# A change to a kernel

A Trainium2 kernel in raw Bass. Each change is traced through the code before it is run; then its result is given, and at the end why.

## The inputs

From the reference program:

~~~python
kernel_name = 'mk_adj_resnorm_d1_adj_r2_3b2b76'
_drawn_inputs = setup_inputs
def setup_inputs(seed: int=0):
    np.random.seed(seed)
    _w = jnp.asarray
    def _rec_inputs():
        import jax
        import jax.numpy as jnp
        _gk = jax.random.key(seed)
        x = -0.0002422 + 1 * jax.random.normal(jax.random.fold_in(_gk, 1), (128, 64, 512), jnp.float32)
        _a = jax.random.bernoulli(jax.random.fold_in(_gk, 2), 0.125, (128, 64, 64))
        _a = jnp.logical_or(_a, jnp.swapaxes(_a, -1, -2))
        _a = jnp.logical_or(_a, jnp.eye(64, dtype=bool))
        adj = _a.astype(jnp.int32)
        return (x, adj)
    x, adj = _rec_inputs()
    def _L0_gnn_setup():
        import jax, jax.numpy as jnp
        import numpy as np
        IN_DIM = 512
        OUT_DIM = 512
        BATCH = 128
        NUM_OBJS = 100
        key = jax.random.key(seed)
        k1, k2, k3, k4, k5 = jax.random.split(key, 5)
        stdv = 1.0 / np.sqrt(OUT_DIM)
        feature = jax.random.normal(k1, (BATCH, NUM_OBJS, IN_DIM), dtype=jnp.float32)
        graph = jax.random.randint(k2, (BATCH, NUM_OBJS, NUM_OBJS), 0, 2, dtype=jnp.int32)
        weight = jax.random.uniform(k3, (IN_DIM, OUT_DIM), dtype=jnp.float32, minval=-stdv, maxval=stdv)
        wq = jax.random.uniform(k4, (IN_DIM, OUT_DIM), dtype=jnp.float32, minval=-stdv, maxval=stdv)
        wk = jax.random.uniform(k5, (IN_DIM, OUT_DIM), dtype=jnp.float32, minval=-stdv, maxval=stdv)
        return {'feature': feature, 'graph': graph, 'weight': weight, 'wq': wq, 'wk': wk}
    _L0_gnn_all = _L0_gnn_setup()
    _L0_gnn_in = {k: v for k, v in _L0_gnn_all.items() if k in ('weight', 'wq', 'wk')}
    del _L0_gnn_all
    return {'x': x, 'adj': adj, 'L0_gnn_weight': _L0_gnn_in['weight'], 'L0_gnn_wq': _L0_gnn_in['wq'], 'L0_gnn_wk': _L0_gnn_in['wk']}
def setup_inputs(seed=0):
    import zlib
    import numpy as np
    out = dict(_drawn_inputs(seed))
    spreads = {}
    factors = {}
    for name, (base, spread) in spreads.items():
        noise = np.random.default_rng([zlib.crc32(name.encode()), seed]).standard_normal(out[name].shape)
        drawn = base * np.exp(spread * noise) if base else spread * noise
        out[name] = jnp.asarray(drawn.astype(out[name].dtype))
    for name, factor in factors.items():
        out[name] = (out[name] * factor).astype(out[name].dtype)
    return out
~~~

## The kernel

This version passes the check below. Parts that the changes do not touch are left out, as marked.

~~~python
from contextlib import ExitStack
import concourse.bass as bass
from concourse import mybir
ALU = mybir.AluOpType
ACT = mybir.ActivationFunctionType
AX_X = mybir.AxisListType.X
F32 = mybir.dt.float32
F32R = mybir.dt.float32r
I32 = mybir.dt.int32
P = 128
Q = 32
EPS = 1e-5
HIGH, LOW = 0, 1
def gnn_layer(nc: bass.Bass, x, adj, weight, wq, wk, out):
    B, N, D = x.shape
    C = D // P
    R = 4
    TB = P // N
    GB = R * TB
    ROWS = R * P
    G = B // GB
    H = C // 2
    W = D // 2
    assert D == 512 and N == 64 and B % (2 * GB) == 0 and ROWS == D and P // Q == C
    x_rows = x.rearrange("(g r b) n d -> g (b n) r d", r=R, b=TB)
    out_rows = out.rearrange("(g r b) n d -> g (b n) r d", r=R, b=TB)
    x_cols = x.rearrange("(g b) (k a) (q f) -> g q a (b k) f", b=GB, a=Q, f=P)
    wk_cols = wk.rearrange("(t j a) (q f) -> j q a t f", j=C, a=Q, f=P)
    w_rows = weight.rearrange("(q b e) d -> q e b d", q=C, e=Q)
    wq_rows = wq.rearrange("(j p) d -> p j d", p=P)
    adj_blocks = adj.rearrange("(r t) (k a) (h c) -> t h k a r c", t=TB, a=Q, c=Q)
    with ExitStack() as ctx:
# ... lines 33 to 36 left out
        w_split = sb("w_split", [P, C, 2, D], F32R)
        m_split = sb("m_split", [P, 7, H, 2, W], F32R)
        xT = sb("xT", [P, 2, C, 2, ROWS], F32R)
        zT = sb("zT", [P, C, 2, ROWS], F32R)
        t_raw = sb("t_raw", [P, 4, H, W])
        t_split = sb("t_split", [P, 4, H, 2, W], F32R)
# ... lines 43 to 45 left out
        x_sb = sb("x_sb", [P, 2, R, D])
        x_quads = sb("x_quads", [P, ROWS // Q, P])
        halfT = sb("halfT", [P, 2, H, ROWS])
        w_raw = x_sb[:, 1]
        wq_raw = x_sb[:, 0]
        wk_quads = t_raw[:].rearrange("p i k n -> p (i k n)").rearrange("p (k f) -> p k f", f=P)
        t_first = x_sb[:, 0].rearrange("p i (k n) -> p i k n", n=W)
# ... lines 53 to 57 left out
        adj_sb = sb("adj_sb", [P, G * R, N], I32)
# ... lines 59 to 78 left out
        x_quads_loaded, adj_loaded = sem("x_quads_loaded"), sem("adj_loaded")
        x_tile1_loaded, x_tiles23_loaded, x_tile0_loaded = sem("x_tile1_loaded"), sem("x_tiles23_loaded"), sem("x_tile0_loaded")
        w_loaded = [sem(f"w_loaded{h}") for h in range(2)]
# ... lines 82 to 84 left out
        tile_turned, tile_high, tile_low = sem("tile_turned"), sem("tile_high"), sem("tile_low")
        wq_turned, wq_high, wq_low = sem("wq_turned"), sem("wq_high"), sem("wq_low")
        wk_turned, wk_high, wk_low = sem("wk_turned"), sem("wk_high"), sem("wk_low")
        x_loaded = [sem("x_loaded0"), sem("x_loaded1")]
        stored = [sem("stored0"), sem("stored1")]
        blocks_cleared = sem("blocks_cleared")
        constants_ready = sem("constants_ready")
        turned = sem("turned")
        turned_high, turned_low = sem("turned_high"), sem("turned_low")
        w_high, w_low = sem("w_high"), sem("w_low")
        w_low_pool = sem("w_low_pool")
        m_ready, m_high, m_low = sem("m_ready"), sem("m_high"), sem("m_low")
        z_done, z_kept, z_added = sem("z_done"), sem("z_kept"), sem("z_added")
        z_high, z_low, z_low_pool = sem("z_high"), sem("z_low"), sem("z_low_pool")
        t_added, t_high, t_low = sem("t_added"), sem("t_high"), sem("t_low")
        m_kept = sem("m_kept")
        m_added, m_sums_high, m_sums_low = sem("m_added"), sem("m_sums_high"), sem("m_sums_low")
        v_ready, v_high, v_low = sem("v_ready"), sem("v_high"), sem("v_low")
        logits_ready = sem("logits_ready")
# ... lines 104 to 111 left out
        stats_ready, moments_ready = sem("stats_ready"), sem("moments_ready")
# ... lines 113 to 115 left out
        def halves_before(g):
            return 2 * g - 2
# ... lines 118 to 126 left out
        def z_place(k, g, first):
            return 7 * g + (FIRST_Z_ORDER if first else Z_ORDER).index(k) + 1
        def z_block(s, J, n):
            return zT[:, J * H:(J + 1) * H, s, n * W:(n + 1) * W]
        def two_rows(flat):
            return flat.rearrange("p (j n) -> p j n", n=W)
        FIRST_UNITS = ((1, 0), (1, 1), (2, 0), (2, 1), (3, 0), (3, 1), (1, 2), (2, 2), (3, 2), (1, 3), (2, 3), (3, 3))
        TURN_WQ_AFTER = (3, 2)
        END_BANKS = (attended[0], attended[1], product[0], product[1], attended[0])
        END = R - 1
        END_V_BANKS = (product[3], product[2])
        HALF_ROWS = (slice(0, D // 2), slice(D // 2, D))
        m_banks = [raw_logits[:, 0:2].rearrange("p r s n -> p (r s n)"),
                   raw_logits[:, 2:4].rearrange("p r s n -> p (r s n)"), attended[0][:], attended[1][:]]
        def load_tiles(queue, quadrants, first, last, loaded):
# ... lines 142 to 156 stand in the diff
            return wqT[:, :, s].rearrange("p b (k q a) -> p b k q a", k=C, q=C)[:, :, :, j]
        def steps(engine, step):
            step(0, 0, 0, first=True)
            with engine.Fori(0, (G - 2) // 2) as i:
                step(2 * i + 1, i, 1)
                step(2 * i + 2, i + 1, 0)
            step(G - 1, (G - 1) // 2, 1, last=True)
        block = ctx.enter_context(nc.Block())
        @block.sync
        def _(sp):
            def load_quads(dst, src, loaded):
                for q in range(C):
                    sp.dma_start(dst[q * Q:(q + 1) * Q], src[q]).then_inc(loaded, 16)
# ... lines 170 to 175 stand in the diff
                sp.dma_start(wq_raw[:, h * H:(h + 1) * H], wq_rows[:, h * H:(h + 1) * H]).then_inc(wq_loaded[h], 16)
            for j in M_ORDER[1:]:
                load_quads(wk_quads[:, C * j:C * j + C], wk_cols[j], wk_loaded[j])
            for t in range(TB):
                for h in range(N // Q):
# ... lines 181 to 206 stand in the diff
                else:
                    sp.wait_ge(normalised_end, 1)
                sp.dma_start(out_rows[G - 1, :, r], x_sb[:, 1, r]).then_inc(stored[1], 16)
            sp.wait_ge(stored[0], 16 * (1 + G // 2))
            sp.wait_ge(stored[1], 16 * (G // 2 + R))
        @block.tensor
        def _(pe):
            def split_product(bank, stationary, moving, chunks=range(C), starts=True, last=C - 1, goes_on=False):
                for c in chunks:
                    for s, t in ((HIGH, HIGH), (HIGH, LOW), (LOW, HIGH)):
                        mm = nc.tensor.matmul(bank, stationary(c, s), moving(c, t),
                                              start=(starts and c == 0 and s == t), stop=(c == last and s == LOW),
                                              skip_group_check=goes_on)
                return mm
            def right(k, slot, kk, t):
                if k in RIGHT_SUM:
                    return t_split[:, RIGHT_SUM[k], kk, t, :]
                c = kk if k == 1 else H + kk
                n = 1 if k == 3 else 0
                return xT[:, slot, c, t, n * W:(n + 1) * W]
            def z_product(g, slot, k):
                if k in RIGHT_SUM:
                    pe.wait_ge(t_low, 4 * g + RIGHT_SUM[k] + 1)
                for j in range(H):
                    mm = split_product(product[Z_BANK[k]][:, j * W:(j + 1) * W],
                                       lambda c, s: m_split[:, LEFT[k], c, s, j * P:(j + 1) * P],
                                       lambda c, s: right(k, slot, c, s), chunks=range(H), starts=k in (1, 2, 5) and j == 0,
                                       last=H - 1, goes_on=True)
                mm.then_inc(z_done, 1)
            def v_tile(slot, r, banks=V_BANK):
# ... lines 237 to 245 stand in the diff
                                         start=(c == 0), stop=False)
                        mm = nc.tensor.matmul(raw_logits[:, r, HIGH], zT[:, c, LOW, rows],
                                              xT[:, slot, c, HIGH, rows], start=False, stop=(c == C - 1))
                mm.then_inc(logits_ready, 1)
            def v_end_half(h):
                split_product(END_V_BANKS[h][:, HALF_ROWS[h]], lambda c, s: xT[:, 1, c, s, END * P:(END + 1) * P],
                              lambda c, s: w_split[:, c, s, HALF_ROWS[h]]).then_inc(v_ready, 1)
            def attend_end(r, n, cols=slice(0, D)):
                pe.wait_ge(v_low, R * (G - 1) + n)
                if n == R + 1:
                    pe.wait_ge(residual_added, R * (G - 1) + 1)
                if r == 0:
                    pe.wait_ge(blocks_high, 2 * G)
                    pe.wait_ge(blocks_low, 2 * G)
# ... lines 260 to 275 left out
            def turn_wq(j):
                pe.wait_ge(wq_loaded[j // H], 16)
                for b in range(C):
                    mm = nc.tensor.transpose(m_banks[j][:, b * P:(b + 1) * P],
                                             wq_raw[:, j].rearrange("p (o b) -> p b o", b=C)[:, b], identity[:])
# ... lines 281 to 287 left out
            for r, c in FIRST_UNITS:
                if c == 0:
                    pe.wait_ge(tile_low, r)
                if c < H:
                    pe.wait_ge(w_low, c + 1)
                else:
                    pe.wait_ge(w_low_pool, c - H + 1)
                mm = split_product(product[V_BANK[r]][:], lambda c, s: xT[:, 0, c, s, r * P:(r + 1) * P],
                                   lambda c, s: w_split[:, c, s, :], chunks=[c])
                if c == C - 1:
                    mm.then_inc(v_ready, 1)
                if (r, c) == TURN_WQ_AFTER:
                    pe.wait_ge(identity_ready, 2)
                    for j in range(C):
                        turn_wq(j)
            pe.wait_ge(wq_low, C)
            for n, j in enumerate(M_ORDER):
# ... lines 305 to 307 left out
            pe.wait_ge(tile_low, R)
            def first_z():
                def v_half(h):
                    if h == 0:
                        pe.wait_ge(v_low, R - 1)
                    return split_product(product[FIRST_V_BANK[0]][:], lambda c, s: xT[:, 0, c, s, 0:P],
                                         lambda c, s: w_split[:, c, s, :], chunks=range(h * H, (h + 1) * H))
# ... lines 315 to 326 left out
                v_half(1).then_inc(v_ready, 1)
# ... lines 328 to 331 left out
            def step(g, half, slot, first=False, last=False):
                if first:
                    first_z()
                    logits_of(g, slot)
                    pe.wait_ge(v_low, R)
                    return
                pe.wait_ge(turned_low, halves_before(g) + 2)
                pe.wait_ge(v_low, R * g - R + 1)
                z_product(g, slot, 2)
                pe.wait_ge(v_low, R * g - R + 2)
                z_product(g, slot, 1)
                pe.wait_ge(v_low, R * g - R + 3)
                z_product(g, slot, 5)
                pe.wait_ge(z_kept, 3 * g + 1)
                z_product(g, slot, 6)
                for r in (0, 1):
                    attend(g - 1, r)
                pe.wait_ge(z_kept, 3 * g + 2)
                z_product(g, slot, 7)
                for r in (2, 3):
                    attend(g - 1, r)
                pe.wait_ge(z_kept, 3 * g + 3)
                z_product(g, slot, 4)
                pe.wait_ge(z_added, 3 * g + 2)
                z_product(g, slot, 3)
                if last:
                    end_of(g, slot)
                    return
                pe.wait_ge(z_added, 3 * g + 1)
                v_tile(slot, 0)
                logits_of(g, slot)
                v_tile(slot, 1)
                v_tile(slot, 2)
                v_tile(slot, 3)
            def end_of(g, slot):
                pe.wait_ge(z_added, 3 * g + 1)
                for chunks in (range(0, 3), range(3, C)):
# ... lines 369 to 372 left out
                mm.then_inc(v_ready, 1)
# ... lines 374 to 382 left out
            steps(pe, step)
        @block.scalar
        def _(act):
            def turn_high(u, s, h, dst):
                act.wait_ge(turned, u + 1)
                nc.scalar.copy(dst[:, h * H:(h + 1) * H, HIGH, :], halfT[:, s]).then_inc(turned_high, 1)
            def tile_part(r, n):
                act.wait_ge(tile_turned, n + 1)
# ... lines 391 to 397 left out
            def w_part(c):
                act.wait_ge(w_loaded[c // H], 16 * C)
                nc.scalar.copy(w_split[:, c, HIGH, :], w_raw[:, c, :]).then_inc(w_high, 1)
            def m_part(j):
                act.wait_ge(m_ready, M_ORDER.index(j) + 1)
                if j < H:
                    nc.scalar.copy(m_split[:, 0, j, HIGH, :], m_banks[j][:, 0:W]).then_inc(m_high, 1)
                else:
                    nc.scalar.copy(m_split[:, 1:3, j - H, HIGH, :], two_rows(m_banks[j])).then_inc(m_high, 1)
# ... lines 407 to 413 left out
            def keep(g, i, k, first=False):
                act.wait_ge(z_done, z_place(k, g, first))
                nc.scalar.copy(parts[:, i], product[0][:]).then_inc(z_kept, 1)
            def added_part(g, i, J, n):
                act.wait_ge(z_added, 3 * g + i + 1)
                nc.scalar.copy(z_block(HIGH, J, n), two_rows(parts[:, 3 + i])).then_inc(z_high, 1)
            def z21_part(g, first=False):
                act.wait_ge(z_done, z_place(4, g, first))
                nc.scalar.copy(z_block(HIGH, 1, 0), two_rows(product[0][:])).then_inc(z_high, 1)
            def t_part(g, i, sums=t_raw):
                act.wait_ge(t_added, 4 * g + i + 1)
                nc.scalar.copy(t_split[:, i, :, HIGH, :], sums[:, i]).then_inc(t_high, 1)
            def v_part(g, r, n=None):
                act.wait_ge(v_ready, R * g + (r if n is None else n) + 1)
                bank = (V_BANK if n is None else FIRST_V_BANK)[r]
                nc.scalar.copy(v[:, r, HIGH, :], product[bank][:]).then_inc(v_high, 1)
            def v_end_part(h):
                act.wait_ge(v_ready, R * G + h)
                nc.scalar.copy(v[:, END, HIGH, HALF_ROWS[h]], END_V_BANKS[h][:, HALF_ROWS[h]]).then_inc(v_high, 1)
            def normalise_tile(slot, r):
                nc.scalar.activation(x_sb[:, slot, r, :], x_sb[:, slot, r, :], ACT.Identity, bias=shift[:, r:r + 1],
# ... lines 435 to 449 left out
            for j in range(1, C):
                wq_part(j)
            tile_part(0, 3)
            v_part(0, FIRST_TILES[0], 0)
            wk_part(2)
            t_part(0, 0, t_first)
            v_part(0, FIRST_TILES[1], 1)
            t_part(0, 1, t_first)
            wk_part(1)
            v_part(0, FIRST_TILES[2], 2)
            t_part(0, 2, t_first)
            keep_m(0)
            m_part(0)
            wk_part(3)
            t_part(0, 3, t_first)
            m_part(2)
            m_sums_part(0)
            keep_m(1)
            m_part(1)
            m_part(3)
            m_sums_part(1)
# ... lines 471 to 515 stand in the diff
                    nc.scalar.copy(blocks[t * N:(t + 1) * N, HIGH, :, t * N:(t + 1) * N],
                                   probs[t * N:(t + 1) * N]).then_inc(blocks_high, 1)
                if last:
                    v_part(g, 1)
                    v_part(g, 2)
# ... lines 521 to 526 stand in the diff
                act.wait_ge(shift_ready, G + r)
                normalise_tile(1, r)
        @block.vector
        def _(dve):
            def turn(u, h, src, first=False):
                if not first:
                    dve.wait_ge(turned_low, u - 1)
                nc.vector.transpose(halfT[:, h].rearrange("p b (k a) -> p b k a", a=Q),
                                    src.rearrange("p k (b c) -> p b k c", c=Q)[:, h * H:(h + 1) * H]).then_inc(turned, 1)
            def turn_tile(r, loaded):
                dve.wait_ge(loaded, 16 * C)
                nc.vector.transpose(tileT[:, r].rearrange("p b (k a) -> p b k a", a=Q),
                                    x_quads[:, C * r:C * r + C].rearrange("p k (b c) -> p b k c", c=Q)
                                    ).then_inc(tile_turned, 1)
            def tile_part(r, n):
                dve.wait_ge(tile_high, n + 1)
                rows = slice(r * P, (r + 1) * P)
                nc.vector.tensor_tensor(xT[:, 0, :, LOW, rows], tileT[:, r], xT[:, 0, :, HIGH, rows].bitcast(F32),
                                        ALU.subtract).then_inc(tile_low, 1)
# ... lines 546 to 549 left out
            def turn_wk(j):
                dve.wait_ge(wk_loaded[j], 16 * C)
                nc.vector.transpose(wk_turned_chunk[j].rearrange("p b (k a) -> p b k a", a=Q),
                                    wk_quads[:, C * j:C * j + C].rearrange("p k (c b) -> p b k c", c=Q)
# ... lines 554 to 561 left out
            def m_part(j):
                dve.wait_ge(m_high, M_ORDER.index(j) + 1)
                if j < H:
                    nc.vector.tensor_tensor(m_split[:, 0, j, LOW, :], m_banks[j][:, 0:W],
                                            m_split[:, 0, j, HIGH, :].bitcast(F32), ALU.subtract).then_inc(m_low, 1)
                else:
                    nc.vector.tensor_tensor(m_split[:, 1:3, j - H, LOW, :], two_rows(m_banks[j]),
                                            m_split[:, 1:3, j - H, HIGH, :].bitcast(F32),
                                            ALU.subtract).then_inc(m_low, 1)
            def add_m(k):
                near, far = parts[:, 2 * k], m_banks[H + k]
# ... lines 573 to 585 left out
            def add_up(g, i, k, kept, first=False):
                dve.wait_ge(z_done, z_place(k, g, first))
                dve.wait_ge(z_kept, 3 * g + kept + 1)
                nc.vector.tensor_tensor(parts[:, 3 + i], product[Z_BANK[k]][:], parts[:, kept],
                                        ALU.add).then_inc(z_added, 1)
            def z21_part(g):
                dve.wait_ge(z_high, C * g + 3)
                nc.vector.tensor_tensor(z_block(LOW, 1, 0), two_rows(product[0][:]), z_block(HIGH, 1, 0).bitcast(F32),
                                        ALU.subtract).then_inc(z_low, 1)
            def z12_part(g):
                dve.wait_ge(z_high, C * g + 4)
                nc.vector.tensor_tensor(z_block(LOW, 0, 1), two_rows(parts[:, 5]), z_block(HIGH, 0, 1).bitcast(F32),
                                        ALU.subtract).then_inc(z_low, 1)
            def x_block(h, n, first):
                if first:
                    return tileT[:, n * H:(n + 1) * H, h * H:(h + 1) * H].rearrange("p r b n -> p b r n")
# ... lines 602 to 613 stand in the diff
                        dve.wait_ge(t_low, 4 * g - 4 + i + 1)
                    if after:
                        dve.wait_ge(t_added, 4 * g + after)
                    nc.vector.tensor_tensor(t_places(i, first), in0, in1, ALU.subtract).then_inc(t_added, 1)
            def w_part(c):
                dve.wait_ge(w_high, c + 1)
                low_part(w_split[:, c], w_raw[:, c, :]).then_inc(w_low, 1)
            def v_part(g, r, n=None):
                dve.wait_ge(v_high, R * g + (r if n is None else n) + 1)
                low_part(v[:, r], product[(V_BANK if n is None else FIRST_V_BANK)[r]][:]).then_inc(v_low, 1)
            def add_residual(g, slot, r):
                dve.wait_ge(out_ready, R * g + r + 1)
                nc.vector.tensor_tensor(x_sb[:, slot, r, :], attended[r % 2][:], x_sb[:, slot, r, :],
                                        ALU.add).then_inc(residual_added, 1)
            def take_stats(g, slot, r):
                dve.wait_ge(residual_added, R * g + r + 1)
                nc.vector.bn_stats(stats[:, r, :], x_sb[:, slot, r, :]).then_inc(stats_ready, 1)
            def v_end_part(h):
                dve.wait_ge(v_high, R * G + h)
                nc.vector.tensor_tensor(v[:, END, LOW, HALF_ROWS[h]], END_V_BANKS[h][:, HALF_ROWS[h]],
                                        v[:, END, HIGH, HALF_ROWS[h]].bitcast(F32), ALU.subtract).then_inc(v_low, 1)
            def add_residual_end(r, n, cols=slice(0, D)):
                dve.wait_ge(out_ready, R * (G - 1) + n)
                nc.vector.tensor_tensor(x_sb[:, 1, r, cols], END_BANKS[n - 1][:, cols], x_sb[:, 1, r, cols],
                                        ALU.add).then_inc(residual_added, 1)
            def aggregate_end(r):
                dve.wait_ge(stats_ready, R * (G - 1) + r + 1)
                aggregate([r])
            def residual_pair(g, slot, r):
                for tile in (r, r + 1):
                    add_residual(g, slot, tile)
                for tile in (r, r + 1):
                    take_stats(g, slot, tile)
            def aggregate(tiles):
                for r in tiles:
                    nc.vector.bn_aggr(moments[:, r, :], stats[:, r, :]).then_inc(moments_ready, 1)
            def make_mask(g):
                nc.vector.tensor_scalar(linked[:], adj_sb[:, bass.ts(g, R)], 0.0, None,
                                        ALU.not_equal).then_inc(compared, 1)
                dve.wait_ge(compared, g + 1)
                nc.vector.transpose(mask[:].rearrange("m r n -> m (r n)"),
                                    linked[:].rearrange("m r n -> m (r n)")).then_inc(mask_ready, 1)
            def fold_and_mask(g):
                dve.wait_ge(logits_ready, g + 1)
                for t in range(TB):
                    nc.vector.tensor_reduce(logits[t * N:(t + 1) * N],
                                            raw_logits[t * N:(t + 1) * N].rearrange("p r s n -> p r n s")
                                            [:, :, t * N:(t + 1) * N], AX_X, ALU.add).then_inc(folded, 1)
                dve.wait_ge(folded, 2 * g + 2)
                dve.wait_ge(mask_ready, g + 1)
                nc.vector.scalar_tensor_tensor(out=logits[:], in0=logits[:], scalar=0.0, in1=mask[:],
                                               op0=ALU.max, op1=ALU.mult).then_inc(masked, 1)
            def subtract_max(g):
                dve.wait_ge(masked, g + 1)
                nc.vector.tensor_reduce(neg_max[:], logits[:], AX_X, ALU.max, negate=True).then_inc(max_ready, 1)
                dve.wait_ge(max_ready, g + 1)
                nc.vector.tensor_tensor(logits[:], logits[:], neg_max[:].unsqueeze(2).broadcast_to([P, R, N]),
                                        ALU.add).then_inc(shifted, 1)
            def softmax(g, first):
                dve.wait_ge(exp_ready, g + 1)
                nc.vector.tensor_reduce(total[:], logits[:], AX_X, ALU.add).then_inc(total_ready, 1)
                dve.wait_ge(total_ready, g + 1)
                nc.vector.reciprocal(inverse[:], total[:]).then_inc(inverse_ready, 1)
                if not first:
                    dve.wait_ge(blocks_high, 2 * g)
                dve.wait_ge(inverse_ready, g + 1)
                nc.vector.tensor_tensor(probs[:], logits[:], inverse[:].unsqueeze(2).broadcast_to([P, R, N]),
                                        ALU.mult).then_inc(probs_ready, 1)
            def blocks_part(g):
                dve.wait_ge(probs_ready, g + 1)
                for t in range(TB):
                    dve.wait_ge(blocks_high, 2 * g + t + 1)
                    place = slice(t * N, (t + 1) * N)
                    nc.vector.tensor_tensor(blocks[place, LOW, :, place], probs[place],
                                            blocks[place, HIGH, :, place].bitcast(F32),
                                            ALU.subtract).then_inc(blocks_low, 1)
# ... lines 690 to 693 left out
            turn_tile(2, x_tiles23_loaded)
            turn_tile(3, x_tiles23_loaded)
            tile_part(2, 1)
            tile_part(3, 2)
            turn_wk(0)
            turn_tile(0, x_tile0_loaded)
            wq_part(0)
            wk_part(0)
            for j in range(1, C):
# ... lines 703 to 709 stand in the diff
            v_part(0, FIRST_TILES[1], 1)
            wk_part(1)
            turn_wk(3)
            v_part(0, FIRST_TILES[2], 2)
            m_part(0)
            wk_part(3)
            m_part(2)
            add_m(0)
            m_sums_part(0)
            m_part(1)
# ... lines 720 to 781 stand in the diff
            add_residual_end(1, 2)
            take_stats(G - 1, 1, 0)
            v_end_part(0)
            aggregate_end(0)
            take_stats(G - 1, 1, 1)
            add_residual_end(2, 3)
            aggregate_end(1)
            v_end_part(1)
            take_stats(G - 1, 1, 2)
            add_residual_end(END, R, HALF_ROWS[0])
            aggregate_end(2)
            for h in range(2):
                if h == 1:
                    add_residual_end(END, R + 1, HALF_ROWS[1])
                dve.wait_ge(residual_added, R * G + h)
                nc.vector.bn_stats(stats_end[:, h, :], x_sb[:, 1, END, HALF_ROWS[h]]).then_inc(stats_ready, 1)
            dve.wait_ge(stats_ready, R * G + 1)
            nc.vector.bn_aggr(moments[:, END, :], stats_end[:]).then_inc(moments_ready, 1)
            dve.wait_ge(moments_ready, R * G)
            dve.wait_ge(rstd_ready, G + END)
            nc.vector.tensor_scalar(x_sb[:, 1, END, :], x_sb[:, 1, END, :], moments[:, END, 0:1], rstd[:, END:R],
                                    ALU.subtract, ALU.mult).then_inc(normalised_end, 1)
        @block.gpsimd
        def _(pool):
# ... lines 806 to 813 left out
            for c in range(H, C):
                pool.wait_ge(w_high, c + 1)
                nc.gpsimd.tensor_tensor(w_split[:, c, LOW, :], w_raw[:, c, :], w_split[:, c, HIGH, :].bitcast(F32),
                                        ALU.subtract).then_inc(w_low_pool, 1)
            def turn_low(u, h, slot):
                pool.wait_ge(turned_high, u + 1)
                nc.gpsimd.tensor_tensor(xT[:, slot, h * H:(h + 1) * H, LOW, :], halfT[:, h],
                                        xT[:, slot, h * H:(h + 1) * H, HIGH, :].bitcast(F32),
                                        ALU.subtract).then_inc(turned_low, 1)
            def scale_of(n, tiles):
                nc.gpsimd.tensor_tensor(var_eps[:, tiles], moments[:, tiles, 1], eps[:, tiles],
                                        ALU.add).then_inc(var_ready, 1)
                pool.wait_ge(var_ready, n)
                nc.gpsimd.tensor_tensor(rstd[:, tiles], var_eps[:, tiles], minus_half[:, tiles],
                                        ALU.pow).then_inc(rstd_ready, 1)
            def scale_and_shift(n, tiles):
                scale_of(n, tiles)
                pool.wait_ge(rstd_ready, n)
                nc.gpsimd.tensor_tensor(mean_rstd[:, tiles], moments[:, tiles, 0], rstd[:, tiles],
                                        ALU.mult).then_inc(mean_ready, 1)
                pool.wait_ge(mean_ready, n)
                nc.gpsimd.tensor_tensor(shift[:, tiles], mean_rstd[:, tiles], minus_one[:, tiles],
                                        ALU.mult).then_inc(shift_ready, 1)
            def added_part(g, i, high, J, n):
                pool.wait_ge(z_high, C * g + high)
                nc.gpsimd.tensor_tensor(z_block(LOW, J, n), two_rows(parts[:, 3 + i]), z_block(HIGH, J, n).bitcast(F32),
                                        ALU.subtract).then_inc(z_low_pool, 1)
            def t_part(g, i, sums=t_raw):
                pool.wait_ge(t_high, 4 * g + i + 1)
                nc.gpsimd.tensor_tensor(t_split[:, i, :, LOW, :], sums[:, i], t_split[:, i, :, HIGH, :].bitcast(F32),
                                        ALU.subtract).then_inc(t_low, 1)
# ... lines 845 to 862 stand in the diff
                pool.wait_ge(moments_ready, R * (G - 1) + r + 1)
                if r == 0:
                    pool.wait_ge(v_high, R * (G - 1) + 2)
                if r < END:
                    scale_and_shift(G + r, slice(r, r + 1))
                else:
                    scale_of(G + r, slice(r, r + 1))
_INS = ["x", "adj", "L0_gnn_weight", "L0_gnn_wq", "L0_gnn_wk"]
# ... lines 871 to 885 left out
~~~

## The check

Each version is built for the chip and then run in the instruction-level simulator with its race detector on. The run must end, and the outputs must be finite and agree with the reference within bounds. A version can fail by a data race, a semaphore race, a deadlock, NaN or inf, wrong values, a read of memory that it has not written, or a refusal by the build. The simulator fills memory that was never written with NaN and refuses most reads of bytes that still belong to an earlier tile.

## Change 1, to the kernel above

~~~diff
--- before.py
+++ after.py
@@ -142,15 +142,13 @@
             blocks_of = slice(first * C, (last + 1) * C)
             for q in quadrants:
                 queue.dma_start(x_quads[q * Q:(q + 1) * Q, blocks_of], x_cols[0, q, :, blocks_of]).then_inc(loaded, 16)
+        def load_w(queue, quadrants, h):
+            for q in quadrants:
+                queue.dma_start(w_raw[q * Q:(q + 1) * Q, h * H:(h + 1) * H],
+                                w_rows[q, :, h * H:(h + 1) * H]).then_inc(w_loaded[h], 16)
         def load_front(queue, quadrants):
-            def load_w(h):
-                for q in quadrants:
-                    queue.dma_start(w_raw[q * Q:(q + 1) * Q, h * H:(h + 1) * H],
-                                    w_rows[q, :, h * H:(h + 1) * H]).then_inc(w_loaded[h], 16)
             load_tiles(queue, quadrants, 1, 1, x_tile1_loaded)
-            load_w(0)
-            load_tiles(queue, quadrants, 2, 3, x_tiles23_loaded)
-            load_w(1)
+            load_w(queue, quadrants, 0)
         def turned_wq(j):
             return m_banks[j].rearrange("p (b k a) -> p b k a", b=C, a=Q)
         def wq_columns(j, s):
@@ -170,6 +168,8 @@
             for slot in range(2):
                 sp.sem_inc(stored[slot], 16)
             load_front(sp, (0, 1))
+            load_tiles(sp, range(C), 2, 3, x_tiles23_loaded)
+            load_w(sp, range(C), 1)
             load_quads(wk_quads[:, 0:C], wk_cols[0], wk_loaded[0])
             load_tiles(sp, range(C), 0, 0, x_tile0_loaded)
             for h in range(2):
@@ -181,26 +181,33 @@
                     for k in range(N // Q):
                         sp.dma_start(adj_sb[(t * 2 + h) * Q:(t * 2 + h + 1) * Q, :, k * Q:(k + 1) * Q],
                                      adj_blocks[t, h, k]).then_inc(adj_loaded, 16)
-            def store(g, slot):
+            def load_turned(g):
+                if g == 0:
+                    sp.wait_ge(tile_turned, R)
+                else:
+                    sp.wait_ge(turned, halves_before(g) + 2)
+                load_quads(x_quads[:], x_cols[g + 1], x_quads_loaded)
+            def load_rows(g):
+                slot = g % 2
+                sp.wait_ge(stored[slot], 16 * (g // 2 + 1))
+                sp.dma_start(x_sb[:, slot], x_rows[g]).then_inc(x_loaded[slot], 16)
+            def store(g):
                 sp.wait_ge(normalised, R * (g + 1))
-                sp.dma_start(out_rows[g], x_sb[:, slot]).then_inc(stored[slot], 16)
-            def step(g, half, slot, first=False, last=False):
-                if not last:
-                    if first:
-                        sp.wait_ge(tile_turned, R)
-                    else:
-                        sp.wait_ge(turned, halves_before(g) + 2)
-                    load_quads(x_quads[:], x_cols[g + 1], x_quads_loaded)
-                if first:
-                    sp.wait_ge(t_low, 4)
-                elif slot == 1:
-                    sp.wait_ge(w_low, H)
-                    sp.wait_ge(w_low_pool, C - H)
-                sp.wait_ge(stored[slot], 16 * (half + 1))
-                sp.dma_start(x_sb[:, slot], x_rows[g]).then_inc(x_loaded[slot], 16)
-                if not first:
-                    store(g - 1, 1 - slot)
-            steps(sp, step)
+                sp.dma_start(out_rows[g], x_sb[:, g % 2]).then_inc(stored[g % 2], 16)
+            load_turned(0)
+            sp.wait_ge(w_low, H)
+            sp.wait_ge(w_low_pool, C - H)
+            load_rows(1)
+            sp.wait_ge(t_low, 4)
+            load_rows(0)
+            load_turned(1)
+            load_turned(2)
+            for g in range(G - 1):
+                if g + 3 < G - 1:
+                    load_turned(g + 3)
+                store(g)
+                if g + 2 < G:
+                    load_rows(g + 2)
             for r in range(R):
                 if r < END:
                     sp.wait_ge(normalised, R * (G - 1) + r + 1)
@@ -237,9 +244,10 @@
                 split_product(product[banks[r]][:], lambda c, s: xT[:, slot, c, s, r * P:(r + 1) * P],
                               lambda c, s: w_split[:, c, s, :]).then_inc(v_ready, 1)
             def logits_of(g, slot):
-                pe.wait_ge(z_low, 2 * g + 2)
-                pe.wait_ge(z_low_pool, 2 * g + 2)
                 for r in range(R):
+                    if r % H == 0:
+                        pe.wait_ge(z_low, 2 * g + r // H + 1)
+                        pe.wait_ge(z_low_pool, 2 * g + r // H + 1)
                     rows = slice(r * P, (r + 1) * P)
                     for c in range(C):
                         nc.tensor.matmul(raw_logits[:, r], zT[:, c, HIGH, rows], xT[:, slot, c, :, rows],
@@ -471,45 +479,46 @@
             def step(g, half, slot, first=False, last=False):
                 def turn_part(h):
                     turn_high(halves_before(g + 1) + h, h, h, xT[:, 1 - slot])
-                if not first:
-                    act.wait_ge(logits_ready, g)
-                    act.wait_ge(v_ready, R * g)
+                def t_parts(tiles):
+                    for i in tiles:
+                        t_part(g + 1, i)
                 if first:
                     keep(g, 0, 1, first)
                     added_part(g, 0, 0, 0)
+                    keep(g, 1, 6, first)
                     turn_part(0)
-                    keep(g, 1, 6, first)
-                    turn_part(1)
                     keep(g, 2, 7, first)
                     v_part(g, 0, 3)
+                    added_part(g, 1, 1, 1)
+                    z21_part(g, first)
+                    turn_part(1)
+                    added_part(g, 2, 0, 1)
+                    t_parts(range(4))
                 else:
-                    keep(g, 0, 1)
+                    act.wait_ge(logits_ready, g)
+                    act.wait_ge(v_ready, R * g)
                     if not last:
                         turn_part(0)
+                        turn_part(1)
+                    keep(g, 0, 1)
                     added_part(g, 0, 0, 0)
                     keep(g, 1, 6)
+                    keep(g, 2, 7)
+                    added_part(g, 1, 1, 1)
+                    z21_part(g)
                     if not last:
-                        turn_part(1)
-                    keep(g, 2, 7)
-                added_part(g, 1, 1, 1)
-                z21_part(g, first)
-                added_part(g, 2, 0, 1)
-                if not first:
+                        t_parts((0, 1))
+                    added_part(g, 2, 0, 1)
+                    if not last:
+                        t_parts((2, 3))
                     act.wait_ge(out_ready, R * g)
                     v_part(g, 0)
-                if not last:
-                    act.wait_ge(z_done, z_place(4, g, first))
-                    for i in range(4):
-                        t_part(g + 1, i)
-                if not first:
                     normalise(g - 1, 1 - slot)
                     if not last:
                         v_part(g, 1)
                 act.wait_ge(shifted, g + 1)
                 nc.scalar.activation(logits[:], logits[:], ACT.Exp).then_inc(exp_ready, 1)
-                if not first and not last:
-                    v_part(g, 2)
-                elif first:
+                if first:
                     act.wait_ge(blocks_cleared, 1)
                 act.wait_ge(probs_ready, g + 1)
                 for t in range(TB):
@@ -521,6 +530,7 @@
                     v_end_part(0)
                     v_end_part(1)
                 elif not first:
+                    v_part(g, 2)
                     v_part(g, 3)
             steps(act, step)
             for r in range(END):
@@ -602,12 +612,12 @@
                 return halfT[:, h, :, n * W:(n + 1) * W]
             def t_places(i, first):
                 return t_first[:, i].rearrange("p k (r n) -> p k r n", n=P) if first else t_raw[:, i]
-            def add_t(g, first=False):
-                for i, (in0, in1, after) in enumerate((
-                        (x_block(0, 1, first), x_block(0, 0, first), 0),
-                        (x_block(1, 1, first), t_places(0, first), 1),
-                        (x_block(1, 1, first), x_block(0, 1, first), 0),
-                        (x_block(1, 0, first), t_places(1, first), 2))):
+            def add_t(g, sums, first=False):
+                for i in sums:
+                    in0, in1, after = ((x_block(0, 1, first), x_block(0, 0, first), 0),
+                                       (x_block(1, 1, first), t_places(0, first), 1),
+                                       (x_block(1, 1, first), x_block(0, 1, first), 0),
+                                       (x_block(1, 0, first), t_places(1, first), 2))[i]
                     if first:
                         dve.wait_ge(wq_turned, C)
                     else:
@@ -703,7 +713,7 @@
                 wq_part(j)
             tile_part(0, 3)
             turn_wk(2)
-            add_t(0, first=True)
+            add_t(0, range(4), first=True)
             wk_part(2)
             turn_wk(1)
             v_part(0, FIRST_TILES[0], 0)
@@ -720,62 +730,78 @@
             m_part(3)
             add_m(1)
             m_sums_part(1)
-            dve.wait_ge(adj_loaded, 16 * 8)
-            def step(g, half, slot, first=False, last=False):
-                u = halves_before(g + 1)
-                if not last:
-                    dve.wait_ge(x_quads_loaded, 16 * C * (g + 1))
-                    if first:
-                        dve.wait_ge(tile_low, R)
-                        dve.wait_ge(t_added, 4)
-                    turn(u, 0, x_quads[:], first)
-                add_up(g, 0, 2, 0, first)
-                if not last:
-                    turn(u + 1, 1, x_quads[:], first)
-                if not first:
-                    dve.wait_ge(x_loaded[1 - slot], 16 * (half + slot))
-                    residual_pair(g - 1, 1 - slot, 0)
-                add_up(g, 1, 5, 2, first)
+            def turn_half(g, h, first=False):
+                dve.wait_ge(x_quads_loaded, 16 * C * (g + 1))
                 if first:
-                    v_part(g, 0, 3)
-                if not first:
-                    for r in (2, 3):
-                        add_residual(g - 1, 1 - slot, r)
-                    take_stats(g - 1, 1 - slot, 2)
-                z21_part(g)
-                add_up(g, 2, 3, 1, first)
-                if not first:
-                    take_stats(g - 1, 1 - slot, 3)
-                if not first:
-                    dve.wait_ge(stats_ready, R * g)
-                z12_part(g)
-                if not first:
-                    aggregate(range(R))
-                if last:
-                    make_mask(g)
-                if last:
-                    fold_and_mask(g)
-                    subtract_max(g)
-                    softmax(g, first)
-                    v_part(g, 0)
-                    blocks_part(g)
-                    v_part(g, 1)
-                    return
-                if not first:
-                    v_part(g, 0)
-                add_t(g + 1)
-                make_mask(g)
+                    dve.wait_ge(tile_low, R)
+                    dve.wait_ge(t_added, 4)
+                turn(halves_before(g + 1) + h, h, x_quads[:], first)
+            def rest(g):
                 fold_and_mask(g)
                 subtract_max(g)
-                if not first:
-                    v_part(g, 1)
-                softmax(g, first)
-                if not first:
-                    v_part(g, 2)
+                v_part(g, 1)
+                softmax(g, False)
                 blocks_part(g)
-                if not first:
-                    v_part(g, 3)
-            steps(dve, step)
+                v_part(g, 2)
+                v_part(g, 3)
+            def first_step():
+                add_up(0, 0, 2, 0, True)
+                turn_half(0, 0, True)
+                add_up(0, 1, 5, 2, True)
+                v_part(0, 0, 3)
+                turn_half(0, 1, True)
+                z21_part(0)
+                add_up(0, 2, 3, 1, True)
+                z12_part(0)
+                add_t(1, range(4))
+                make_mask(0)
+                fold_and_mask(0)
+                subtract_max(0)
+                softmax(0, True)
+                blocks_part(0)
+            def step(g, half, slot, after_first=False, last=False):
+                if not last:
+                    turn_half(g, 0)
+                    turn_half(g, 1)
+                if not after_first:
+                    rest(g - 1)
+                if not last:
+                    add_t(g + 1, (0, 1, 2))
+                add_up(g, 0, 2, 0)
+                if not last:
+                    add_t(g + 1, (3,))
+                make_mask(g)
+                dve.wait_ge(x_loaded[1 - slot], 16 * (half + slot))
+                for r in (0, 1):
+                    add_residual(g - 1, 1 - slot, r)
+                take_stats(g - 1, 1 - slot, 0)
+                add_up(g, 1, 5, 2)
+                take_stats(g - 1, 1 - slot, 1)
+                for r in (2, 3):
+                    add_residual(g - 1, 1 - slot, r)
+                z21_part(g)
+                add_up(g, 2, 3, 1)
+                for r in (2, 3):
+                    take_stats(g - 1, 1 - slot, r)
+                dve.wait_ge(stats_ready, R * g)
+                z12_part(g)
+                aggregate(range(R))
+                if not last:
+                    v_part(g, 0)
+            dve.wait_ge(adj_loaded, 16 * 8)
+            first_step()
+            step(1, 0, 1, after_first=True)
+            with dve.Fori(0, (G - 4) // 2) as i:
+                step(2 * i + 2, i + 1, 0)
+                step(2 * i + 3, i + 1, 1)
+            step(G - 2, (G - 2) // 2, 0)
+            step(G - 1, (G - 1) // 2, 1, last=True)
+            fold_and_mask(G - 1)
+            subtract_max(G - 1)
+            softmax(G - 1, False)
+            v_part(G - 1, 0)
+            blocks_part(G - 1)
+            v_part(G - 1, 1)
             dve.wait_ge(x_loaded[1], 16 * (G // 2))
             add_residual_end(0, 1)
             v_part(G - 1, 2)
@@ -845,18 +871,26 @@
             for i in range(4):
                 t_part(0, i, t_first)
             def step(g, half, slot, first=False, last=False):
+                if first:
+                    added_part(g, 0, 1, 0, 0)
+                    turn_low(0, 0, 1)
+                    added_part(g, 1, 2, 1, 1)
+                    turn_low(1, 1, 1)
+                else:
+                    if not last:
+                        for h in range(2):
+                            turn_low(halves_before(g + 1) + h, h, 1 - slot)
+                    added_part(g, 0, 1, 0, 0)
+                    added_part(g, 1, 2, 1, 1)
                 if not last:
-                    turn_low(halves_before(g + 1), 0, 1 - slot)
-                added_part(g, 0, 1, 0, 0)
-                if not last:
-                    turn_low(halves_before(g + 1) + 1, 1, 1 - slot)
-                added_part(g, 1, 2, 1, 1)
+                    for i in (0, 1):
+                        t_part(g + 1, i)
                 if not first:
                     pool.wait_ge(moments_ready, R * g)
                     pool.wait_ge(v_high, R * g - R + 2)
                     scale_and_shift(g, slice(0, R))
                 if not last:
-                    for i in range(4):
+                    for i in (2, 3):
                         t_part(g + 1, i)
             steps(pool, step)
             for r in range(R):
~~~

### Trace

1. Hunks in order, with B=128, G=16, R=C=4, H=2, W=256.
 - Loads: `load_w` takes a queue; `load_front` keeps only tile 1 and W half 0. SP alone now loads tiles 2-3 and W half 1 (`x_tiles23_loaded`, `w_loaded[1]`).
 - SP: the looped `step` becomes unrolled `load_turned`, `load_rows`, `store` (`x_quads`, `x_sb`, `stored`, `x_loaded`).
 - PE: `logits_of` waits on `z_low`/`z_low_pool` per pair of tiles.
 - ACT: both `turn_part`s move to the front of a later step; `t_part`s and `v_part(g, 2)` move.
 - DVE: `add_t` takes a list of sums. The step is reordered: both turns, the previous group's softmax (`rest`), then `add_t`.
 - Pool: in a later step both `turn_low`s come first and the `t_part`s split around `scale_and_shift`.

2. Load counts. `turn_tile` waits for `16 * C`=64. SP gives tiles 2-3 four DMAs, so 64. W half 1 also gets 64 from SP. Half 0 and tile 1 get 32 from SP, and the other 32 from the second caller of `load_front`, whose line is left out. These totals agree with the waits.

3. SP row loads. `load_rows(1)` overwrites `w_raw` after `w_low`≥2 and `w_low_pool`≥2. Those are the two DVE and two Pool reads, each behind its ACT read through `w_high`. `load_rows(0)` overwrites `t_first` after `t_low`≥4. `load_rows(2)` needs stored[0]≥32: the initial 16 plus store(0). `load_rows(14)` needs 128: 16 plus seven stores (0 to 12). The tail needs stored[0]=144 (1+8) and stored[1]=192 (1+7+4). All are met. Any alias of `x_sb[:, 1]` in the omitted lines cannot be judged.

4. Can SP block on `load_turned(3)` ahead of `store(0)`? It waits for turned≥6, which step 2's turns give. Those need x_quads_loaded≥192 from `load_turned(2)`, already issued, and step 2 uses x_loaded[1]=16, also issued. Step 3 wants x_loaded[0]≥32, from `load_rows(2)` just after store(0). A middle trip: before `store(4)`, SP waits for turned≥14, given at the start of step 6, while the row load released by store(4) is first needed in step 7. The last, `load_turned(14)`, waits for 28. No cycle here.

5. Split logits wait. Tiles 0 and 1 read `zT` columns of n=0. Block (0,0) is Pool's first low and (1,0) is DVE's first, `z21_part`. So 2g+1 on both covers them, and 2g+2 covers n=1. May PE overwrite `raw_logits` too soon? `rest(g-1)` folds before `z21_part(g)` on DVE; for g=1 the fold is in `first_step`. That closes it.

6. ACT. `turn_part` writes `xT[:, 1 - slot]` after `act.wait_ge(logits_ready, g)` and `act.wait_ge(v_ready, R * g)`, so group g-1's reads are over. The removed `z_place(4)` wait stands inside `z21_part`, ahead of every `t_part`, and so protects `t_split`.

7. Deadlock, first step. ACT runs keep, added, keep, turn_part(0), keep 7, v, added, z21, turn_part(1). DVE runs add_up 0, turn 0, add_up 1, v, turn 1, z21. Turned≥1 arrives before `add_up(0, 1, 5, 2, True)` needs z_kept=3, and z_high=3 is not behind turn_part(1). No cycle.

8. Deadlock, step g. ACT's step g-1 waits for `shifted` g, supplied by `rest(g-1)`; that needs logits_ready g, and ACT's `v_part(g-1, 1)`, for which `rest` waits next, precedes the Exp. `v_part` 2 and 3 follow the blocks on both engines. Pool takes moments_ready R*g after DVE's `z12_part`, for which ACT needs no Pool result of that point. For g=15, `rest(14)` precedes the last products, and fold(15) follows as before. The DVE loop covers steps 2 to 13, then 14 and 15, with half=g//2.

9. Write-after-read on `halfT`: turn u waits turned_low≥u-1, covering Pool and ACT. DVE's own `add_t(g)` reads precede `v_part(g-1, 0)`, whose v_high comes after ACT's `t_parts((2, 3))`. Ordered.

10. Read-after-write on `halfT`: what lies between the turns and `add_t`? Formerly `z21_part` waited for `z_high`, raised by ACT after `turn_part(1)` had waited for `turned`, so both turns had completed. In `first_step`, `z12_part` waits z_high≥4, which ACT raises after turn_part(1); still covered.

11. Steps 2 to 14: turn, turn, `rest(g-1)`, then `add_t`. `rest` folds and then waits `dve.wait_ge(folded, 2 * g + 2)` on later work of the same in-order queue, so the turns are behind it.

12. Step 1 has `after_first=True`, which skips `rest`. The DVE stream is turn u=2 (writes `halfT[:, 0]`; waits turned_low≥1), turn u=3 (writes `halfT[:, 1]`; waits turned_low≥2), then `add_t(2, (0, 1, 2))`. Sum 0 reads `x_block(0, 1)` and `x_block(0, 0)`, both `halfT[:, 0]`, after only `dve.wait_ge(t_low, 5)`. Does t_low=5 imply turned=3? It comes from Pool's `t_part(1, 0)` in step 0, after turn_low u=1, and ACT's t_part(1, 0) hangs on t_added=5 from `first_step`. Neither depends on turn u=2; turned_low=2 concerns u=1. Sum 0 has `after`=0, so no `t_added` wait either.

13. So sum 0 reads what turn u=2 wrote with no semaphore between them. The Trainium skill's Vector engine page says the DRAIN does not make a same-engine read-after-write safe; it also reports that one intervening op removed the stale read, an observation on silicon rather than an ordering edge. Elsewhere the kernel waits between such pairs even with an op between, as in the two `add_residual`s followed by `take_stats`, which waits for `residual_added`. Sum 1 waits t_added≥9, after sum 0, so later sums are covered.

14. Weighing. Counts, banks and cycles close. The one open access is in step 1: `halfT[:, 0]` written by turn u=2 and read by sum 0 with no path through a semaphore. It is there on every schedule; what remains uncertain is whether the detector accepts queue order with one op between. A data race on DVE's own `halfT` is the forecast.

Verdict before the run: it fails with a data race (chance of passing: 36 in 100).

### Result

The version failed with a data race.

~~~text
RaceCondition: Single-core race (core 0)
READ(halfT) without proper synchronization with prior op WRITE(halfT) which is DVE instruction #68, but this READ is only synchronized with DVE instructions through #65.
Prior Instruction I-1730 : DVE StreamTranspose wait:S[turned_low]>=1 out=[dt.float32@halfT_set:[[2048, 128], [1, 1024]]] in=[dt.float32@x_quads_set:[[2048, 128], [32, 2], [128, 16], [1, 32]]]  update:S[turned]++1
Current Instruction I-1735 : DVE TensorTensor wait:S[t_low]>=5 out=[dt.float32@t_raw_set:[[2048, 128], [1, 512]]] in=[dt.float32@halfT_set+256:[[2048, 128], [512, 2], [1, 256]], dt.float32@halfT_set:[[2048, 128], [512, 2], [1, 256]]] op=AluOpType.subtract  update:S[t_added]++1
~~~

## Trying a fix

Steps 12 and 13 found it. I-1730, waiting `turned_low`>=1, is turn u=2, DVE #68; I-1735, waiting `t_low`>=5, is sum 0 of `add_t(2, (0, 1, 2))`, synchronized through #65. It needs `turned` awaited at that call; 2g+2 counts both halves of every step.

~~~diff
--- before.py
+++ after.py
@@ -767,4 +767,5 @@
                     rest(g - 1)
                 if not last:
+                    dve.wait_ge(turned, halves_before(g + 1) + 2)
                     add_t(g + 1, (0, 1, 2))
                 add_up(g, 0, 2, 0)
~~~

At g=1 the wait asks for `turned`>=4, raised by turns u=2 and u=3, which stand earlier in the same queue, so it cannot deadlock. Later steps ask for 2g+2 in the same way, and `first_step` stays covered by `z12_part`. The added wait takes no space. The remaining risk is a second race or a wrong bank order that the first race hid in the reordered later steps; the printed counts show none. Chance of passing: 82 in 100.

The patched version passed the check.

The run confirms that the pair at step 1 is ordered and that no second fault shows; the patched version was not run on a chip. The wait cures the fault. It asks slightly more than sum 0 needs: `turned`>=2g+1 covers `halfT[:, 0]`. Sum 1 reads `halfT[:, 1]`, but its own wait for `t_added`>=4g+5, raised by sum 0 behind both turns, already covers that. No part of the change is given up.

## Why change 1 failed

The message supplies the rule: queue order on DVE alone does not count as synchronization. Before the change, `z21_part` and `z12_part` stood between the turns and `add_t` in every step, and their `z_high` waits ordered the pair.

Whether a chip is harmed is unclear and was not run: the Trainium skill's Vector engine page measured that one intervening DVE op removed the stale read, and turn u=3 stands between here.

The trace in hindsight. Steps 12 and 13 decided it and hold. Step 9 gives the wrong reason for g=1: in `first_step`, `v_part(0, 0, 3)` stands before `add_t(1, range(4))`, so its `v_high` cannot order those reads. There the `exp_ready` wait in `softmax(0, True)` is enough to order them, because ACT's `t_parts(range(4))` precede its Exp, so the conclusion of step 9 stands.

The result settles step 14's doubt: one op in between does not satisfy the detector. The patched version keeps the SP, ACT and Pool order that steps 3 to 9 cleared, and its pass fits that reading. Whether steps 2 to 14 would have been accepted without the new wait, as step 11 argues, was not run. Step 2 rested on a left-out second `load_front` call, and step 3 left aliases of `x_sb[:, 1]` open.

To carry over. When a same-engine producer is moved next to its consumer and a variant of the step skips the code between, find for that variant a semaphore wait that can be met only after the producer has completed, whether by its own increment, by later work on its queue or by work that waited for it.
